# A change to a kernel

A Trainium2 kernel in raw Bass. Each change is traced through the code before it is run; then its result is given, and at the end why.

## The inputs

From the reference program:

~~~python
kernel_name = 'mk_sandwich_d1_jaxref_r4_d6cbc8'
~~~

The reference program's inputs, by name, type and shape:

~~~text
L0_attn_x: float32 [4, 1024, 256]
L0_attn_W_in: float32 [512, 256]
L0_attn_conv_w: float32 [256, 3]
L0_attn_W_x: float32 [96, 256]
L0_attn_W_dt: float32 [256, 64]
L0_attn_b_dt: float32 [256]
L0_attn_A_log: float32 [256, 16]
L0_attn_D_param: float32 [256]
L0_attn_W_C: float32 [256, 16]
L0_attn_W_out: float32 [256, 256]
L0_ffn_gate_w: float32 [8, 256]
L0_ffn_W1: float32 [8, 256, 1024]
L0_ffn_b1: float32 [8, 1024]
L0_ffn_W2: float32 [8, 1024, 256]
L0_ffn_b2: float32 [8, 256]
L0_ffn_sW1: float32 [256, 1024]
L0_ffn_sb1: float32 [1024]
L0_ffn_sW2: float32 [1024, 256]
L0_ffn_sb2: float32 [256]
~~~

## The kernel

This version passes the check below.

~~~python
import concourse.bass as bass
from concourse import mybir
from contextlib import ExitStack
T, D, F, E, NB, TB = 4096, 256, 1024, 8, 4, 1024
NTOK = T // 128
ROWS = 256
NTILE = (2 * T + E * (ROWS - 1)) // ROWS
NCOL = NTILE * ROWS // 128
CI, CT, CO, CM8, CTH, CTI, CMH, CEP, CP, CR, CV = 0, 128, 256, 384, 392, 408, 448, 456, 457, 458, 586
CW = 650
class Queues:
    ENGINES = ("tensor", "vector", "scalar", "gpsimd", "sync")
    def __init__(self, sem):
        self.items = {e: [] for e in self.ENGINES}
        self.sems = {e: sem("s_" + e) for e in self.ENGINES}
        self.count = {e: 0 for e in self.ENGINES}
    def op(self, engine, fn, *after):
        self.count[engine] += 1
        self.items[engine].append((fn, after, self.sems[engine], 1))
        return (self.sems[engine], self.count[engine], engine)
    def bare(self, engine, fn, *after):
        self.items[engine].append((fn, after, None, 0))
    def dma(self, engine, lane, fn, *after):
        lane.count += 16
        self.items[engine].append((fn, after, lane.sem, 16))
        return (lane.sem, lane.count, lane.sem)
    def play(self, engine, eng):
        seen = {}
        for fn, after, sem, n in self.items[engine]:
            for s, value, key in after:
                if seen.get(key, 0) < value:
                    eng.wait_ge(s, value)
                    seen[key] = value
            i = fn(eng)
            if sem:
                i.then_inc(sem, n)
class Lane:
    def __init__(self, sem):
        self.sem, self.count = sem, 0
class Ring:
    def __init__(self, bufs):
        self.bufs, self.free, self.at = bufs, [() for _ in bufs], -1
        self.held = set()
    def take(self):
        assert len(self.held) < len(self.bufs)
        self.at = (self.at + 1) % len(self.bufs)
        while self.at in self.held:
            self.at = (self.at + 1) % len(self.bufs)
        self.held.add(self.at)
        return self.at, self.bufs[self.at], self.free[self.at]
    def give(self, i, *after):
        self.held.discard(i)
        self.free[i] = after
def build(nc, x, W_inT, conv_w, W_xT, W_dtT, b_dt, A_log, D_param, W_CT, W_outT, gate_wT,
          W1, b1, W2, b2, sW1, sb1, sW2, sb2, cst, sel, out):
    f32, bf16, i32, u32 = mybir.dt.float32, mybir.dt.bfloat16, mybir.dt.int32, mybir.dt.uint32
    ALU, ACT, AX = mybir.AluOpType, mybir.ActivationFunctionType, mybir.AxisListType
    x1_d = nc.dram_tensor("x1_d", [T, D], f32, kind="Internal").ap()
    xn_d = nc.dram_tensor("xn_d", [T, D], f32, kind="Internal").ap()
    sh_d = nc.dram_tensor("sh_d", [T, D], f32, kind="Internal").ap()
    z_d = nc.dram_tensor("z_d", [2 * T, D], f32, kind="Internal").ap()
    ctx = ExitStack()
    with ctx:
        def sb(name, shape, dt=f32):
            return ctx.enter_context(nc.sbuf_tensor(name, shape, dt))
        def sem(name):
            return ctx.enter_context(nc.semaphore(name))
        lanes = {}
        def lane(name):
            if name not in lanes:
                lanes[name] = Lane(sem("l_" + name))
            return lanes[name]
        q = Queues(sem)
        op, dma = q.op, q.dma
        C = sb("C", [128, CW])
        SEL = sb("SEL", [96, 16], bf16)
        ident, tri, ones = C[:, CI:CI + 128], C[:, CT:CT + 128], C[:, CO:CO + 128]
        iom8, thr, tidx = C[:, CM8:CM8 + 8], C[:, CTH:CTH + 16], C[:, CTI:CTI + NTILE]
        mhalf, eps, prow = C[:, CMH:CMH + 8], C[:, CEP:CEP + 1], C[:, CP:CP + 1]
        i128, vtok = C[:, CR:CR + 128], C[:, CV:CV + 64]
        wxz = sb("wxz", [128, 2, 512])
        wx = sb("wx", [128, 2, 176])
        wdc = sb("wdc", [80, 256])
        wout = sb("wout", [128, 2, 256])
        wg = sb("wg", [128, 2, 8])
        cw = sb("cw", [128, 2, 3])
        bdt = sb("bdt", [128, 2])
        nea = sb("nea", [128, 2, 16])
        Dp = sb("Dp", [128, 2])
        s1 = sb("s1", [128, 2, F])
        s2 = sb("s2", [128, 8, D])
        sb1t = sb("sb1t", [128, 8])
        sb2t = sb("sb2t", [128, D])
        lg = sb("lg", [128, NTOK, 8])
        wts = sb("wts", [128, 2, NTOK])
        texp = sb("texp", [128, NTILE], i32)
        idg = sb("idg", [128, NCOL], i32)
        ids = sb("ids", [128, NCOL], i32)
        stats2 = [sb(f"stats{i}", [128, 8, 6]) for i in range(2)]
        mv2 = [sb(f"mv{i}", [128, 8, 2]) for i in range(2)]
        rs2 = [sb(f"rs{i}", [128, 8]) for i in range(2)]
        nm2 = [sb(f"nm{i}", [128, 8]) for i in range(2)]
        ARENA = 45060
        arena = sb("arena", [128, ARENA])
        at = [0]
        def cut(n):
            at[0] += n
            assert at[0] <= ARENA, at[0]
            return arena[:, at[0] - n:at[0]]
        PSUM = ctx.enter_context(nc.psum_tensor("psum", [128, 8 * 512], f32))
        PS = [PSUM[:, 512 * i:512 * i + 512] for i in range(8)]
        def load(dst, src, name="w"):
            return dma("sync", lane(name), lambda e: e.dma_start(dst, src))
        def rows8(a):
            return a.rearrange("(j p) d -> p j d", p=128)
        ringN = Ring([cut(2048).rearrange("p (c t) -> p c t", c=2) for _ in range(2)])
        hT = cut(2048).rearrange("p (f t) -> p f t", f=8)
        ringO = Ring([cut(512).rearrange("p (j d) -> p j d", j=2) for _ in range(2)])
        kept = at[0]
        ringX1 = Ring([cut(512).rearrange("p (j d) -> p j d", j=2) for _ in range(2)])
        TA = cut(2052)
        TBb = cut(2048)
        xnb = TA[:, 0:2048].rearrange("p (j d) -> p j d", j=8)
        xcp = TA.rearrange("p (c t) -> p c t", c=2)
        btmp = [TA[0:96, 0:1024], TA[0:96, 1024:2048]]
        xnT = TBb.rearrange("p (c t) -> p c t", c=2)
        spt = xnT
        xs, dts = [[cut(2048).rearrange("p (c t) -> p c t", c=2) for _ in range(2)] for _ in range(2)]
        us = cut(2048).rearrange("p (c t) -> p c t", c=2)
        zsl = [cut(2048).rearrange("p (j d) -> p j d", j=8) for _ in range(2)]
        dcb = [cut(1024) for _ in range(2)]
        bst = [cut(512).bitcast(bf16) for _ in range(2)]
        ringA = Ring([cut(1024) for _ in range(4)])
        ringS = Ring([cut(1024) for _ in range(7)])
        PA, PB = cut(2048), cut(2048)
        yb = PA.rearrange("p (c t) -> p c t", c=2)
        gb = nb = PB.rearrange("p (j d) -> p j d", j=8)
        gen = Ring(PS[4:8])
        bbr = Ring([PSUM[:, 0:1024], PSUM[:, 1024:2048]])
        st = {"ln": 0, ("ln", 0): (), ("ln", 1): (), "TA": (), "TB": (), "PA": (), "PB": (), "hT": (), "u": [(), ()]}
        R = {}
        x_t = {}
        def load_x(b):
            for h in range(4):
                x_t[b, h] = dma("sync", lane(f"x{h}"), lambda e, h=h: e.dma_start(
                    xnb[:, 2 * h:2 * h + 2, :], rows8(x[b])[:, 2 * h:2 * h + 2, :]), *st["TA"])
        load_x(0)
        load(C[:, :], cst)
        load(cw[:, :, :], conv_w.rearrange("(c p) k -> p c k", p=128))
        t_c = load(wxz[:, :, :], W_inT.rearrange("(c p) e -> p c e", p=128))
        z_wx = op("gpsimd", lambda e: e.memset(wx[:, :, :], 0.0))
        wxv = W_xT.rearrange("(c p) e -> p c e", p=128)
        pieces = [(0, 0, 64), (64, 80, 16)] + [(80 + 32 * g, 64, 16) for g in range(3)]
        for to, fr, n in pieces:
            t_wx = dma("sync", lane("wx"), lambda e, to=to, fr=fr, n=n: e.dma_start(
                wx[:, :, to:to + n], wxv[:, :, fr:fr + n]), z_wx)
        load(wdc[0:64, :], W_dtT, "v")
        load(wdc[64:80, :], W_CT, "v")
        load(bdt[:, :], b_dt, "v")
        load(nea[:, :, :], A_log.rearrange("(c p) n -> p c n", p=128), "v")
        load(SEL[:, :], sel, "v")
        load(Dp[:, :], D_param, "v")
        load(wout[:, :, :], W_outT.rearrange("(c p) e -> p c e", p=128), "v")
        t_v = load(wg[:, :, :], gate_wT.rearrange("(c p) e -> p c e", p=128), "v")
        load(s1[:, :, :], sW1.rearrange("(c p) f -> p c f", p=128), "s")
        load(s2[:, :, :], sW2.rearrange("(c p) h -> p c h", p=128), "s")
        load(sb1t[:, :], sb1, "s")
        t_s = load(sb2t[:, :], sb2.unsqueeze(0).to_broadcast([128, D]), "s")
        def exp_ln():
            q.bare("scalar", lambda e: e.preload_act_table_set("natural_log_exp_and_others"))
        exp_ln()
        t_ea = op("scalar", lambda e: e.activation(nea[:, :, :], nea[:, :, :], ACT.Exp), t_v)
        t_nea = op("gpsimd", lambda e: e.tensor_scalar(
            nea[:, :, :], nea[:, :, :], -1.0, None, ALU.mult), t_ea)
        def layernorm(src, dst, w, *ready, free=(), both=False):
            u = st["ln"] = (st["ln"] + 1) % 2
            stats, mv, rs, nm = stats2[u], mv2[u], rs2[u], nm2[u]
            for j in range(8):
                t = op("vector", lambda e, j=j: e.bn_stats(stats[:, j, :], src(j)), *ready[j])
            for j in range(8):
                t = op("vector", lambda e, j=j: e.bn_aggr(mv[:, j, :], stats[:, j, :]), t, *st["ln", u])
            t = op("vector", lambda e: e.tensor_scalar(rs[:, :], mv[:, :, 1], eps, None, ALU.add), t)
            t = op("gpsimd", lambda e: e.tensor_tensor(rs[:, :], rs[:, :], mhalf, ALU.pow), t)
            yield
            t = op("vector", lambda e: e.scalar_tensor_tensor(
                nm[:, :], mv[:, :, 0], -1.0, rs[:, :], ALU.mult, ALU.mult), t)
            for j in range(8):
                if both and j % 2:
                    w.append(op("vector", lambda e, j=j: e.tensor_scalar(
                        dst(j), src(j), rs[:, j:j + 1], nm[:, j:j + 1], ALU.mult, ALU.add), t, *free))
                    continue
                w.append(op("scalar", lambda e, j=j: e.activation(
                    dst(j), src(j), ACT.Identity, bias=nm[:, j:j + 1], scale=rs[:, j:j + 1]), t, *free))
            st["ln", u] = tuple(w[-2:])
            yield
            yield
        def transposed(src, dst, after, free, w):
            def out(i, ps, h, c, t):
                t = op("scalar", lambda e: e.copy(dst[:, c, 512 * h:512 * h + 512], ps), t, *free)
                gen.give(i, t)
                w[h].append(t)
            held = None
            for h in range(2):
                w.append([])
                for c in range(2):
                    i, ps, fr = gen.take()
                    for j in range(4):
                        t = op("tensor", lambda e, j=j, c=c, h=h, ps=ps: e.transpose(
                            ps[:, 128 * j:128 * j + 128], src(4 * h + j)[:, 128 * c:128 * c + 128],
                            ident), t_c, after[4 * h + j], *fr)
                    if held:
                        out(*held)
                    held = (i, ps, h, c, t)
                    yield
            out(*held)
            yield
        def prep_a(b):
            r = R[b] = {"xt": [], "a": []}
            w, xt, a = [], r["xt"], r["a"]
            yield from layernorm(lambda j: xnb[:, j, :], lambda j: xnb[:, j, :], w,
                                 *[(x_t[b, j // 2], t_c) for j in range(8)], both=b == 0)
            yield from transposed(lambda j: xnb[:, j, :], xnT, w, st["TB"], xt)
            a += [op("gpsimd", lambda e: e.memset(xcp[:, :, 0:1], 0.0), xt[1][1]),
                  op("gpsimd", lambda e: e.memset(xcp[:, :, 1025:1026], 0.0), xt[1][1])]
            for c in range(2):
                for h in range(2):
                    i, ps, fr = gen.take()
                    for k in range(2):
                        t = op("tensor", lambda e, c=c, h=h, k=k, ps=ps: e.matmul(
                            ps, wxz[:, k, 128 * c:128 * c + 128],
                            xnT[:, k, 512 * h:512 * h + 512], start=k == 0, stop=k == 1), *xt[h], *fr)
                    t = op("scalar", lambda e, c=c, h=h, ps=ps: e.copy(
                        xcp[:, c, 1 + 512 * h:513 + 512 * h], ps), t, xt[1][1])
                    gen.give(i, t)
                    a.append(t)
                    yield
        def prep_b(b):
            p, r = b % 2, R[b]
            xt, a = r["xt"], r["a"]
            cv, txs = [], []
            def conv(c):
                t = op("vector", lambda e: e.tensor_scalar(
                    xs[p][:, c, :], xcp[:, c, 1:1025], cw[:, c, 1:2], None, ALU.mult), *a[0:2], *a[2 + 2 * c:4 + 2 * c],
                    *st.get(f"xs{p}", ()))
                t = op("vector", lambda e: e.scalar_tensor_tensor(
                    xs[p][:, c, :], xcp[:, c, 0:1024], cw[:, c, 0:1], xs[p][:, c, :], ALU.mult, ALU.add), t)
                cv.append(op("vector", lambda e: e.scalar_tensor_tensor(
                    xs[p][:, c, :], xcp[:, c, 2:1026], cw[:, c, 2:3], xs[p][:, c, :], ALU.mult, ALU.add), t))
            def gate():
                for g in range(4):
                    i, ps, fr = gen.take()
                    for j in range(2):
                        for k in range(2):
                            t = op("tensor", lambda e, g=g, j=j, k=k, ps=ps: e.matmul(
                                ps[:, 256 * j:256 * j + 256], xnT[:, k, 128 * (2 * g + j):128 * (2 * g + j) + 128],
                                wxz[:, k, 256:512], start=k == 0, stop=k == 1), *xt[1], *fr)
                    z = op("scalar", lambda e, g=g, ps=ps: e.copy(
                        zsl[p][:, 2 * g:2 * g + 2, :], ps), t, *st.get(f"zs{p}", ()))
                    gen.give(i, z)
                    if g % 2 == 0:
                        conv(g // 2)
                    yield
                st["TB"] = (t,)
                r["z"] = z
            yield from gate()
            for c in range(2):
                txs.append(op("scalar", lambda e, c=c: e.activation(
                    xs[p][:, c, :], xs[p][:, c, :], ACT.Silu), cv[c]))
            r["xs"] = txs[1]
            r["zs"] = op("scalar", lambda e: e.activation(zsl[p], zsl[p], ACT.Silu), r["z"])
            exp_ln()
            yield
            yield
            tdc, tb = [], []
            for h in range(2):
                sl = slice(512 * h, 512 * h + 512)
                i, ps, fr = gen.take()
                for k in range(2):
                    t = op("tensor", lambda e, sl=sl, k=k, ps=ps: e.matmul(
                        ps[0:80, :], wx[:, k, 0:80], xs[p][:, k, sl],
                        start=k == 0, stop=k == 1), *txs, t_wx, *fr)
                t = op("scalar", lambda e, sl=sl, ps=ps: e.copy(
                    dcb[p][0:80, sl], ps[0:80, :]), t, *st.get(f"dc{p}", ()))
                tdc.append(t)
                gen.give(i, t)
                yield
            r["dc"] = tdc[1]
            for h in range(2):
                sl = slice(512 * h, 512 * h + 512)
                i, ps, fr = gen.take()
                for k in range(2):
                    tm = op("tensor", lambda e, sl=sl, k=k, ps=ps: e.matmul(
                        ps[0:96, :], wx[:, k, 80:176], xs[p][:, k, sl],
                        start=k == 0, stop=k == 1), *fr)
                tm = op("scalar", lambda e, sl=sl, ps=ps: e.copy(btmp[0][:, sl], ps[0:96, :]), tm, *cv)
                gen.give(i, tm)
                tb.append(tm)
                yield
            t = op("vector", lambda e: e.tensor_copy(bst[p][0:96, :], btmp[0]), *tb, *st.get(f"bst{p}", ()))
            t = op("vector", lambda e: e.tensor_tensor(btmp[1], btmp[0], bst[p][0:96, :], ALU.subtract), t)
            t1 = op("vector", lambda e: e.tensor_copy(bst[p][0:64, :], btmp[1][0:64, :]), t)
            t = op("vector", lambda e: e.tensor_tensor(
                btmp[0][0:32, :], btmp[1][0:32, :], bst[p][0:32, :], ALU.subtract), t1)
            r["bst"] = op("vector", lambda e: e.tensor_copy(bst[p][0:32, :], btmp[0][0:32, :]), t)
            st["TA"] = (r["bst"],)
            if b + 1 < NB:
                load_x(b + 1)
            yield
            v, m = [], []
            for h in range(2):
                sl = slice(512 * h, 512 * h + 512)
                for c in range(2):
                    i, ps, fr = gen.take()
                    t = op("tensor", lambda e, c=c, sl=sl, ps=ps: e.matmul(
                        ps, wdc[0:64, 128 * c:128 * c + 128], dcb[p][0:64, sl],
                        start=True, stop=True), tdc[h], t_v, *fr)
                    u = op("scalar", lambda e, c=c, sl=sl, ps=ps: e.activation(
                        dts[p][:, c, sl], ps, ACT.Relu, bias=bdt[:, c:c + 1]),
                        t, *st.get(f"dt{p}", ()))
                    t = op("scalar", lambda e, c=c, sl=sl, ps=ps: e.activation(
                        spt[:, c, sl], ps, ACT.Abs, bias=bdt[:, c:c + 1]), t, *st["TB"])
                    gen.give(i, u, t)
                    v.append(t)
                    m.append(u)
                yield
            t = op("scalar", lambda e: e.activation(spt, spt, ACT.Exp, scale=-1.0), *v)
            t = op("scalar", lambda e: e.activation(spt, spt, ACT.Ln, bias=1.0), t)
            yield
            r["dt"] = op("vector", lambda e: e.scalar_tensor_tensor(
                dts[p], spt, 1e-5, dts[p], ALU.add, ALU.add), t, *m)
            st["TB"] = (r["dt"],)
            yield
        def scaled(b, c, engine):
            r, p = R[b], b % 2
            r["u", c] = op(engine, lambda e: e.tensor_tensor(
                us[:, c, :], dts[p][:, c, :], xs[p][:, c, :], ALU.mult), r["dt"], r["xs"], *st["u"][c])
        Y = []
        def yout():
            if not Y:
                return
            b, c, i_s, S0, t_sum = Y.pop()
            p, r = b % 2, R[b]
            for h in range(2):
                sl = slice(512 * h, 512 * h + 512)
                i, ps, fr = gen.take()
                tc = op("tensor", lambda e, sl=sl, ps=ps: e.matmul(
                    ps, wdc[64:80, 128 * c:128 * c + 128], dcb[p][64:80, sl],
                    start=True, stop=True), r["dc"], *fr)
                yield
                t = op("vector", lambda e, sl=sl, ps=ps: e.tensor_tensor(
                    yb[:, c, sl], S0[:, sl], ps, ALU.mult), t_sum, tc, *st["PA"])
                gen.give(i, t)
            ringS.give(i_s, t)
            st[f"dc{p}"] = (tc,)
            t = op("vector", lambda e: e.scalar_tensor_tensor(
                yb[:, c, :], xs[p][:, c, :], Dp[:, c:c + 1], yb[:, c, :], ALU.mult, ALU.add), t, r["xs"])
            if c == 1:
                r["y"] = t
                st[f"xs{p}"] = (t, r["u", 0], r["u", 1])
        AHEAD, YOUT = 3, 2
        def main(b):
            p, r = b % 2, R[b]
            bb_of, a_of = {}, {}
            def spread(k):
                i, bb, fr = bbr.take()
                n = k % 16
                for h in range(2):
                    t = op("tensor", lambda e, h=h: e.matmul(
                        bb[:, 512 * h:512 * h + 512], SEL[:, n:n + 1].to_broadcast([96, 128]),
                        bst[p][0:96, 512 * h:512 * h + 512], start=True, stop=True), r["bst"], t_v, *fr)
                bb_of[k] = (i, bb, t)
                st[f"bst{p}"] = (t,)
            def decay(k):
                i, A, fr = ringA.take()
                c, n = k // 16, k % 16
                t = op("scalar", lambda e: e.activation(
                    A, dts[p][:, c, :], ACT.Exp, scale=nea[:, c, n:n + 1]), r["dt"], t_nea, *fr)
                a_of[k] = (i, A, t)
                st[f"dt{p}"] = (t, r["u", 0], r["u", 1]) if k == 31 else ()
            spread(0)
            for k in range(AHEAD):
                decay(k)
            for k in range(32):
                c, n = k // 16, k % 16
                if k == 6:
                    scaled(b, 1, "gpsimd")
                if k + AHEAD < 32:
                    decay(k + AHEAD)
                if k < 31:
                    spread(k + 1)
                i, bb, t_b = bb_of[k]
                t = op("vector", lambda e, bb=bb, c=c: e.tensor_tensor(
                    bb, us[:, c, :], bb, ALU.mult), t_b, r["u", c])
                st["u"][c] = (t,)
                i_s, S, fs = ringS.take()
                ia, A, t_a = a_of[k]
                t_sc = op("vector", lambda e, A=A, bb=bb, S=S: e.tensor_tensor_scan(
                    S, A, bb, 0.0, ALU.mult, ALU.add), t_a, t, *fs)
                ringA.give(ia, t_sc)
                bbr.give(i, t_sc)
                if n == 0:
                    S0, i0, t_p = S, i_s, t_sc
                else:
                    t_p = op("gpsimd", lambda e, S=S, S0=S0: e.tensor_tensor(S0, S0, S, ALU.add), t_p, t_sc)
                    ringS.give(i_s, t_p)
                if n == 15:
                    Y.append((b, c, i0, S0, t_p))
                if n == YOUT:
                    ending = yout()
                if n >= YOUT:
                    next(ending, None)
                yield
        def post(b):
            p, r = b % 2, R[b]
            gt = []
            def gated(g, i, ps, t):
                t = op("vector", lambda e: e.tensor_tensor(
                    gb[:, 2 * g:2 * g + 2, :], zsl[p][:, 2 * g:2 * g + 2, :],
                    ps.rearrange("p (j d) -> p j d", j=2), ALU.mult), t, r["zs"], *st["PB"])
                gen.give(i, t)
                gt.extend([t, t])
            held = None
            for g in range(4):
                i, ps, fr = gen.take()
                for j in range(2):
                    for k in range(2):
                        t = op("tensor", lambda e, g=g, j=j, k=k, ps=ps: e.matmul(
                            ps[:, 256 * j:256 * j + 256], yb[:, k, 128 * (2 * g + j):128 * (2 * g + j) + 128],
                            wout[:, k, :], start=k == 0, stop=k == 1), r["y"], *fr)
                st["PA"] = (t,)
                if held:
                    gated(*held)
                held = (g, i, ps, t)
                yield
            gated(*held)
            st[f"zs{p}"] = r["gated"] = (gt[-1],)
            w = []
            yield from layernorm(lambda j: gb[:, j, :], lambda j: gb[:, j, :], w, *[(t,) for t in gt],
                                 both=b == NB - 1)
            ta = []
            for h in range(4):
                sl = slice(2 * h, 2 * h + 2)
                ix, X1, fx = ringX1.take()
                t_x = dma("sync", lane(f"X{ix}"), lambda e, X1=X1, sl=sl: e.dma_start(
                    X1, rows8(x[b])[:, sl, :]), *fx)
                ta.append(op("vector" if b == NB - 1 else "gpsimd", lambda e, sl=sl, X1=X1: e.tensor_tensor(
                    gb[:, sl, :], X1, gb[:, sl, :], ALU.add), *w[2 * h:2 * h + 2], t_x))
                ringX1.give(ix, ta[-1])
            o1 = dma("sync", lane("x1"), lambda e: e.dma_start(
                rows8(x1_d[TB * b:TB * (b + 1), :]), gb), ta[3])
            yield
            w = []
            yield from layernorm(lambda j: gb[:, j, :], lambda j: nb[:, j, :], w,
                                 *[(ta[j // 2],) for j in range(8)], free=(o1,),
                                 both=b == NB - 1)
            o2 = dma("sync", lane("xn"), lambda e: e.dma_start(
                rows8(xn_d[TB * b:TB * (b + 1), :]), nb), *w[6:8])
            r["stored"] = (o1, o2)
            xt = []
            i_n, nT, fn = ringN.take()
            yield from transposed(lambda j: nb[:, j, :], nT, w, fn, xt)
            r["nT"] = (i_n, nT, xt)
            st["PB"] = (o2, xt[1][1])
            i, ps, fr = gen.take()
            for j in range(8):
                for k in range(2):
                    t = op("tensor", lambda e, j=j, k=k, ps=ps: e.matmul(
                        ps[:, 8 * j:8 * j + 8], nT[:, k, 128 * j:128 * j + 128], wg[:, k, :],
                        start=k == 0, stop=k == 1), *xt[j // 4], *fr)
            t = op("scalar", lambda e, ps=ps: e.copy(
                lg[:, 8 * b:8 * b + 8, :], ps[:, 0:64].rearrange("p (j e) -> p j e", j=8)), t)
            gen.give(i, t)
            r["lg"] = t
            yield
        def shared(b):
            r = R[b]
            i_n, nT, nts = r["nT"]
            for g in range(4):
                xt, direct = nts[g // 2], "direct" in st
                fn = ACT.Gelu if direct else ACT.Identity
                hw = []
                def out(f, i, ps, t, fn=fn):
                    for a in range(2):
                        t = op("scalar", lambda e, a=a: e.activation(
                            hT[:, f + a, :], ps[:, 256 * a:256 * a + 256], fn,
                            bias=sb1t[:, f + a:f + a + 1]), t, *st["hT"])
                        hw.append(t)
                    gen.give(i, t)
                held = None
                for f in range(0, 8, 2):
                    i, ps, fr = gen.take()
                    for a in range(2):
                        for k in range(2):
                            t = op("tensor", lambda e, f=f + a, a=a, k=k, g=g, ps=ps: e.matmul(
                                ps[:, 256 * a:256 * a + 256], s1[:, k, 128 * f:128 * f + 128],
                                nT[:, k, 256 * g:256 * g + 256], start=k == 0, stop=k == 1), t_s, *xt, *fr)
                    if g == 3 and f == 6:
                        ringN.give(i_n, t, r["lg"])
                    if held:
                        out(*held)
                    held = (f, i, ps, t)
                    yield
                out(*held)
                if not direct:
                    hw = [op("scalar", lambda e: e.activation(hT, hT, ACT.Gelu), hw[7])] * 8
                    exp_ln()
                    yield True
                    yield True
                    yield True
                i, ps, fr = gen.take()
                for j in range(2):
                    for f in range(8):
                        t = op("tensor", lambda e, j=j, f=f, ps=ps: e.matmul(
                            ps[:, 256 * j:256 * j + 256], hT[:, f, 128 * j:128 * j + 128], s2[:, f, :],
                            start=f == 0, stop=f == 7), hw[f], *fr)
                        if f % 4 == 3:
                            yield
                st["hT"] = (t,)
                yield True
                io, O, fo = ringO.take()
                for j in range(2):
                    t2 = op("vector", lambda e, j=j, ps=ps, O=O: e.tensor_tensor(
                        O[:, j, :], sb2t[:, :], ps[:, 256 * j:256 * j + 256], ALU.add), t, t_s, *fo)
                gen.give(i, t2)
                o = dma("sync", lane(f"sh{io}"), lambda e, g=g, O=O: e.dma_start(
                    rows8(sh_d[TB * b + 256 * g:TB * b + 256 * g + 256, :]), O), t2)
                ringO.give(io, o)
                r.setdefault("sh", []).append(o)
        def chain(*gens):
            for g in gens:
                yield from g
        def part(side, n):
            for _ in range(n):
                if next(side, None):
                    break
        def experts():
            for b in range(NB - 1):
                while "lg" not in R.get(b, ()):
                    yield
                yield from shared(b)
        beside = experts()
        POST, PREP, NPOST, NPREP = 5, 9, 18, 17
        QUOTA = [0, 1, 2, 2]
        for _ in chain(prep_a(0), prep_b(0)):
            pass
        scaled(0, 0, "vector")
        for b in range(NB):
            ahead = prep_a(b + 1) if b + 1 < NB else iter(())
            late = prep_b(b + 1) if b + 1 < NB else iter(())
            behind = post(b - 1) if b else iter(())
            n_post = n_prep = 0
            for k, _ in enumerate(main(b)):
                if k >= POST:
                    want = -(-NPOST * (k + 1 - POST) // (31 - POST))
                    part(behind, want - n_post)
                    n_post = want
                if k < PREP:
                    part(ahead, 1)
                else:
                    part(ahead, 99)
                    while b and "gated" not in R[b - 1]:
                        part(behind, 1)
                    want = -(-NPREP * (k + 1 - PREP) // (31 - PREP))
                    part(late, want - n_prep)
                    n_prep = want
                part(beside, QUOTA[b])
            part(behind, 99)
            part(late, 99)
            if b + 1 < NB:
                scaled(b + 1, 0, "vector")
        for _ in yout():
            pass
        for _ in post(NB - 1):
            part(beside, 2)
        st["direct"] = True
        last = [(q.sems[e], q.count[e], e) for e in q.ENGINES if q.count[e]]
        for b in range(NB):
            last += list(R[b]["stored"])
        fill = chain(beside, shared(NB - 1))
        def filler(n):
            for _ in range(n):
                next(fill, None)
        at[0] = kept
        oh_at = at[0]
        OHp = cut(2 * 4096).rearrange("p (n m) -> p n m", m=128)
        OHq = cut(2 * 32 * NCOL).rearrange("p (n m) -> p n m", m=NCOL)
        rb = cut(256 * 12)
        at3 = [0]
        def r3(n=256):
            at3[0] += n
            return rb[:, at3[0] - n:at3[0]]
        def v3(a):
            return a.rearrange("p (j e) -> p j e", e=8)
        def over_e(a):
            return a.unsqueeze(2).to_broadcast([128, NTOK, 8])
        def over_j(a):
            return a.unsqueeze(1).to_broadcast([128, NTOK, 8])
        pr, oh1, oh2, eq, M, pre, tot, inc = (r3() for _ in range(8))
        mx, z, ix, m1, m2, cnt = (r3(32) for _ in range(6))
        nt, ts, te, bs = (r3(8) for _ in range(4))
        ntb = r3(128)
        te8 = cut(NTILE * 8)
        texf = cut(NTILE)
        posi, qi, pi = (cut(64).bitcast(i32) for _ in range(3))
        posf, qf, pf = cut(64), cut(64), cut(64)
        vt, ve, vi = cut(NCOL), cut(NCOL), cut(NCOL).bitcast(i32)
        def dve(fn, *after):
            return op("vector", fn, *after)
        t = dve(lambda e: e.reduce_max(mx, lg[:, :, :], axis=AX.X), *last)
        t = dve(lambda e: e.tensor_tensor(v3(pr), lg[:, :, :], over_e(mx), ALU.subtract), t)
        t = op("scalar", lambda e: e.activation(pr, pr, ACT.Exp), t)
        t = dve(lambda e: e.reduce_sum(z, v3(pr), axis=AX.X), t)
        t = dve(lambda e: e.reciprocal(z, z), t)
        t = dve(lambda e: e.tensor_tensor(v3(pr), v3(pr), over_e(z), ALU.mult), t)
        def best(oh, m, t):
            t = dve(lambda e: e.reduce_max(m, v3(pr), axis=AX.X), t)
            t = dve(lambda e: e.tensor_tensor(v3(eq), v3(pr), over_e(m), ALU.is_equal), t)
            t = dve(lambda e: e.tensor_tensor(v3(eq), v3(eq), over_j(iom8), ALU.mult), t)
            t = dve(lambda e: e.tensor_reduce(ix, v3(eq), axis=AX.X, op=ALU.min), t)
            return dve(lambda e: e.tensor_tensor(v3(oh), over_e(ix), over_j(iom8), ALU.is_equal), t)
        t = best(oh1, m1, t)
        t = dve(lambda e: e.scalar_tensor_tensor(pr, oh1, -2.0, pr, ALU.mult, ALU.add), t)
        t = best(oh2, m2, t)
        t_m = dve(lambda e: e.tensor_tensor(M, oh1, oh2, ALU.add), t)
        FILL = 6
        filler(8)
        op("tensor", lambda e: e.matmul(PS[0][:, 0:256], tri, M, start=True, stop=True), t_m, *last)
        t = op("tensor", lambda e: e.matmul(PS[1][:, 0:256], ones, M, start=True, stop=True), t_m)
        t = dve(lambda e: e.tensor_copy(tot, PS[1][:, 0:256]), t)
        dve(lambda e: e.tensor_copy(pre, PS[0][:, 0:256]))
        for x8 in range(8):
            t2 = dve(lambda e, x8=x8: e.tensor_tensor_scan(
                v3(inc)[:, :, x8], ones[:, 0:NTOK], v3(tot)[:, :, x8], 0.0, ALU.mult, ALU.add), t)
        t = dve(lambda e: e.tensor_copy(cnt[:, 0:8], v3(inc)[:, NTOK - 1, :]), t2)
        nt3 = ntb.rearrange("p (e i) -> p e i", i=16)
        t = dve(lambda e: e.tensor_tensor(nt3, cnt[:, 0:8].unsqueeze(2).to_broadcast([128, 8, 16]),
                                          thr.unsqueeze(1).to_broadcast([128, 8, 16]), ALU.is_gt), t)
        t = dve(lambda e: e.reduce_sum(nt, nt3, axis=AX.X), t)
        t_te = dve(lambda e: e.tensor_tensor_scan(te, ones[:, 0:8], nt, 0.0, ALU.mult, ALU.add), t)
        te3 = te8.rearrange("p (i e) -> p i e", e=8)
        t8 = dve(lambda e: e.tensor_tensor(te3, tidx.unsqueeze(2).to_broadcast([128, NTILE, 8]),
                                           te.unsqueeze(1).to_broadcast([128, NTILE, 8]), ALU.is_ge), t_te)
        t = dve(lambda e: e.tensor_tensor(ts, te, nt, ALU.subtract), t_te)
        t8 = dve(lambda e: e.reduce_sum(texf, te3, axis=AX.X), t8)
        t = dve(lambda e: e.tensor_scalar(bs, ts, float(ROWS), None, ALU.mult), t)
        t_ex = dve(lambda e: e.tensor_scalar(texp[:, :], texf, 7.0, None, ALU.min), t8)
        t2 = dve(lambda e: e.tensor_tensor(pre, pre, inc, ALU.add), t2)
        t2 = dve(lambda e: e.tensor_tensor(pre, pre, tot, ALU.subtract), t2)
        t = dve(lambda e: e.tensor_tensor(v3(pre), v3(pre), over_j(bs), ALU.add), t, t2)
        for k, oh in enumerate((oh1, oh2)):
            t1 = dve(lambda e, oh=oh: e.tensor_tensor(oh, oh, pre, ALU.mult), t)
            t1 = dve(lambda e, k=k, oh=oh: e.reduce_sum(posf[:, 32 * k:32 * k + 32], v3(oh), axis=AX.X), t1)
        t = dve(lambda e: e.tensor_copy(posi, posf), t1)
        tq = dve(lambda e: e.tensor_scalar(qi, posi, 7, None, ALU.logical_shift_right), t)
        tp = dve(lambda e: e.tensor_scalar(pi, posi, 127, None, ALU.bitwise_and), t)
        tq = dve(lambda e: e.tensor_copy(qf, qi), tq)
        tp = dve(lambda e: e.tensor_copy(pf, pi), tp)
        TAB = PS[2][:, 0:NCOL]
        for h in range(4):
            sl = slice(16 * h, 16 * h + 16)
            t = dve(lambda e, sl=sl: e.tensor_tensor(
                OHq[:, sl, :], qf[:, sl].unsqueeze(2).to_broadcast([128, 16, NCOL]),
                i128[:, 0:NCOL].unsqueeze(1).to_broadcast([128, 16, NCOL]), ALU.is_equal), tq)
            t1 = dve(lambda e, sl=sl: e.tensor_tensor(
                OHp[:, sl, :], pf[:, sl].unsqueeze(2).to_broadcast([128, 16, 128]),
                i128.unsqueeze(1).to_broadcast([128, 16, 128]), ALU.is_equal), tp)
            t = dve(lambda e, sl=sl: e.tensor_tensor(
                OHq[:, sl, :], OHq[:, sl, :], vtok[:, sl].unsqueeze(2).to_broadcast([128, 16, NCOL]), ALU.mult), t)
            filler(FILL)
            for n in range(16 * h, 16 * h + 16):
                t2 = op("tensor", lambda e, n=n: e.matmul(
                    TAB, OHp[:, n, :], OHq[:, n, :], start=n == 0, stop=n == 63), t, t1)
        t = dve(lambda e: e.tensor_scalar(vt, TAB, float(2 * T), None, ALU.add), t2)
        t_v2 = dve(lambda e: e.tensor_copy(ids[:, :], vt), t)
        t_idg = dve(lambda e: e.tensor_scalar(idg[:, :], ids[:, :], T - 1, None, ALU.bitwise_and), t_v2)
        t = dve(lambda e: e.tensor_tensor(z, m1, m2, ALU.add))
        t = dve(lambda e: e.reciprocal(z, z), t)
        dve(lambda e: e.tensor_tensor(wts[:, 0, :], m1, z, ALU.mult), t)
        t_w = dve(lambda e: e.tensor_tensor(wts[:, 1, :], m2, z, ALU.mult), t)
        routing_end = at[0]
        w1v = W1.rearrange("e (c p) f -> e p c f", p=128)
        w2v = W2.rearrange("e (c p) h -> e p c h", p=128)
        NW = 2
        ringW = Ring([(cut(2048).rearrange("p (c f) -> p c f", c=2),
                       cut(2048).rearrange("p (c h) -> p c h", c=8), cut(8), cut(256)) for _ in range(NW)])
        ringG = Ring([cut(512).rearrange("p (j d) -> p j d", j=2) for _ in range(3)])
        ringX = Ring([cut(512).rearrange("p (c t) -> p c t", c=2) for _ in range(2)])
        ringH = Ring([cut(2048).rearrange("p (f t) -> p f t", f=8) for _ in range(2)])
        ringY = Ring([cut(512).rearrange("p (j d) -> p j d", j=2) for _ in range(3)])
        pX, pH, pY = Ring(PS[0:2]), Ring(PS[3:6]), Ring(PS[6:8])
        table = [(q.sems["vector"], q.count["vector"], "vector")]
        regs = {}
        def read(i):
            def fn(e):
                regs[i] = e.value_load(texp[0:1, i:i + 1], min_val=0, max_val=E - 1)
                return e.dma_start(Ws[i][1][0], w1v[bass.ds(regs[i], 1)].squeeze(0))
            return fn
        def piece(i, n, src):
            return lambda e: e.dma_start(Ws[i][1][n], src(regs[i]))
        Ws, G, XT = {}, {}, {}
        def weights(i):
            iw, W, fw = ringW.take()
            Ws[i] = (iw, W)
            ln = lane(f"W{iw}")
            dma("sync", ln, read(i), t_ex, *fw, *table, *last)
            dma("sync", ln, piece(i, 1, lambda v: w2v[bass.ds(v, 1)].squeeze(0)))
            dma("sync", ln, piece(i, 2, lambda v: b1[bass.ds(v, 1)].squeeze(0)))
            Ws[i] += (dma("sync", ln, piece(i, 3, lambda v: b2[bass.ds(v, 1)].to_broadcast([128, D]))),)
        def gather(i):
            ig, g, fg = ringG.take()
            for j in range(2):
                t = dma("gpsimd", lane(f"G{ig}"), lambda e, g=g, j=j: e.indirect_dma_start(
                    g[:, j, :], None, xn_d,
                    bass.IndirectOffsetOnAxis(ap=idg[:, 2 * i + j:2 * i + j + 1].bitcast(u32), axis=0)),
                    t_idg, *fg, *table, *last)
            G[i] = (ig, g, t)
        def turn(i):
            ig, g, t_g = G[i]
            ix_, ps, fr = pX.take()
            for c in range(2):
                for j in range(2):
                    t = op("tensor", lambda e, c=c, j=j, ps=ps, g=g: e.transpose(
                        ps[:, 256 * c + 128 * j:256 * c + 128 * j + 128], g[:, j, 128 * c:128 * c + 128],
                        ident), t_g, *done, *fr)
            ringG.give(ig, t)
            ixs, xT, fx = ringX.take()
            t_x = op("vector", lambda e, ps=ps, xT=xT: e.tensor_copy(
                xT, ps.rearrange("p (c t) -> p c t", c=2)), t, *fx)
            pX.give(ix_, t_x)
            XT[i] = (ixs, xT, t_x)
        for i in range(min(NW, NTILE)):
            weights(i)
        for i in range(3):
            gather(i)
        for _ in fill:
            pass
        done = [(q.sems[e], q.count[e], e) for e in ("tensor", "scalar", "vector")]
        turn(0)
        scat = []
        for i in range(NTILE):
            iw, (w1, w2, bb1, bb2), t_wt = Ws[i]
            ixs, xT, t_x = XT[i]
            ih, h, fh = ringH.take()
            hw = []
            for f in range(0, 8, 2):
                ip, ps, fr = pH.take()
                for a in range(2):
                    for k in range(2):
                        t = op("tensor", lambda e, f=f + a, a=a, k=k, ps=ps, w1=w1, xT=xT: e.matmul(
                            ps[:, 256 * a:256 * a + 256], w1[:, k, 128 * f:128 * f + 128], xT[:, k, :],
                            start=k == 0, stop=k == 1), t_x, t_wt, *fr)
                for a in range(2):
                    t2 = op("scalar", lambda e, f=f + a, a=a, ps=ps, h=h, bb1=bb1: e.activation(
                        h[:, f, :], ps[:, 256 * a:256 * a + 256], ACT.Gelu, bias=bb1[:, f:f + 1]), t, t_wt, *fh)
                    hw.append(t2)
                pH.give(ip, t2)
            ringX.give(ixs, t)
            if i + 1 < NTILE:
                turn(i + 1)
            ip, ps, fr = pY.take()
            for j in range(2):
                for f in range(8):
                    t = op("tensor", lambda e, j=j, f=f, ps=ps, h=h, w2=w2: e.matmul(
                        ps[:, 256 * j:256 * j + 256], h[:, f, 128 * j:128 * j + 128], w2[:, f, :],
                        start=f == 0, stop=f == 7), hw[f], *fr)
            ringH.give(ih, t)
            iy, y, fy = ringY.take()
            for j in range(2):
                t2 = op("vector", lambda e, j=j, ps=ps, y=y, bb2=bb2: e.tensor_tensor(
                    y[:, j, :], bb2, ps[:, 256 * j:256 * j + 256], ALU.add), t, t_wt, *fy)
            pY.give(ip, t2)
            ringW.give(iw, t2, t)
            if i + 3 < NTILE:
                gather(i + 3)
            for j in range(2):
                o = dma("gpsimd", lane(f"Y{iy}"), lambda e, i=i, j=j, y=y: e.indirect_dma_start(
                    z_d, bass.IndirectOffsetOnAxis(ap=ids[:, 2 * i + j:2 * i + j + 1].bitcast(u32), axis=0),
                    y[:, j, :], None, bounds_check=2 * T - 1, oob_is_err=False), t2, t_v2)
            ringY.give(iy, o)
            scat = (scat + [o])[-3:]
            if i + NW < NTILE:
                weights(i + NW)
        at[0] = oh_at
        ringL = Ring([tuple(cut(2048).rearrange("p (j d) -> p j d", j=8) for _ in range(2)) for _ in range(NB)])
        assert at[0] <= routing_end
        at[0] = routing_end
        Zs = [tuple(cut(512).rearrange("p (j d) -> p j d", j=2) for _ in range(2)) for _ in range(4 * NB)]
        routed = [(q.sems[e], q.count[e], e) for e in ("tensor", "scalar", "vector")]
        Lb = {}
        for b in range(NB):
            Lb[b] = ringL.take()
        def load_l(b):
            il, (XX, S), fl = Lb[b]
            rows = slice(TB * b, TB * (b + 1))
            dma("sync", lane(f"L{il}"), lambda e, rows=rows, S=S: e.dma_start(
                S, rows8(sh_d[rows, :])), *done, *R[b]["sh"], *fl)
            Lb[b] += (dma("sync", lane(f"L{il}"), lambda e, rows=rows, XX=XX: e.dma_start(
                XX, rows8(x1_d[rows, :])), *R[b]["stored"], *fl),)
        for b in range(NB):
            load_l(b)
        t_zs = []
        for n, Z in enumerate(Zs):
            for k in range(2):
                r0 = T * k + 256 * n
                t_z = dma("sync", lane(f"Z{n}"), lambda e, k=k, Z=Z, r0=r0: e.dma_start(
                    Z[k], rows8(z_d[r0:r0 + 256, :])), *scat, *last, *routed)
            t_zs.append(t_z)
        def finish(b, norm, w):
            il, (XX, S), fl, t_l = Lb[b]
            for _ in norm:
                pass
            outs = []
            for h in range(4):
                sl = slice(2 * h, 2 * h + 2)
                t = dve(lambda e, sl=sl: e.tensor_tensor(
                    XX[:, sl, :], XX[:, sl, :], S[:, sl, :], ALU.add), *w[2 * h:2 * h + 2], t_l)
                outs.append(dma("sync", lane(f"out{h}"), lambda e, sl=sl: e.dma_start(
                    rows8(out[b])[:, sl, :], XX[:, sl, :]), t))
            ringL.give(il, *outs)
        held = None
        for b in range(NB):
            il, (XX, S), fl, t_l = Lb[b]
            sw = []
            for g in range(4):
                Z, t_z = Zs[4 * b + g], t_zs[4 * b + g]
                for j in range(2 * g, 2 * g + 2):
                    n = 8 * b + j
                    for k in range(2):
                        t = dve(lambda e, j=j, n=n, k=k, S=S, Z=Z: e.scalar_tensor_tensor(
                            S[:, j, :], Z[k][:, j % 2, :], wts[:, k, n:n + 1], S[:, j, :], ALU.mult, ALU.add),
                            t_z, t_l, t_w, *([t] if k else []))
                    sw.append((t,))
            w = []
            norm = layernorm(lambda j, S=S: S[:, j, :], lambda j, S=S: S[:, j, :], w, *sw, both=b == NB - 1)
            next(norm)
            if held:
                finish(*held)
            held = (b, norm, w)
        finish(*held)
        block = ctx.enter_context(nc.Block())
        @block.tensor
        def _(eng):
            q.play("tensor", eng)
        @block.vector
        def _(eng):
            q.play("vector", eng)
        @block.scalar
        def _(eng):
            q.play("scalar", eng)
        @block.gpsimd
        def _(eng):
            q.play("gpsimd", eng)
        @block.sync
        def _(eng):
            q.play("sync", eng)
            for ln in lanes.values():
                eng.wait_ge(ln.sem, ln.count)
def kernel(**inputs):
    import numpy as np
    import concourse.bacc as bacc
    from concourse import mybir as mb
    from concourse.bass_utils import run_bass_kernel_spmd as run
    import ml_dtypes
    def a(name):
        return np.ascontiguousarray(inputs[name])
    def t(name):
        return np.ascontiguousarray(np.asarray(inputs[name]).T)
    def cols(name):
        return np.ascontiguousarray(np.asarray(inputs[name]).reshape(-1, 128).T)
    cst = np.zeros((128, CW), np.float32)
    cst[:, CI:CI + 128] = np.eye(128)
    cst[:, CT:CT + 128] = np.triu(np.ones((128, 128)), 1)
    cst[:, CO:CO + 128] = 1.0
    cst[:, CM8:CM8 + 8] = np.arange(8) - 8.0
    cst[:, CTH:CTH + 16] = np.arange(16) * float(ROWS)
    cst[:, CTI:CTI + NTILE] = np.arange(NTILE)
    cst[:, CMH:CMH + 8] = -0.5
    cst[:, CEP] = 1e-5
    cst[:, CP] = np.arange(128)
    cst[:, CR:CR + 128] = np.arange(128)
    cst[:, CV:CV + 64] = np.arange(64) * 128.0 + np.arange(128)[:, None] - 2.0 * T
    sel = np.zeros((96, 16), ml_dtypes.bfloat16)
    for g in range(3):
        sel[32 * g:32 * g + 16] = np.eye(16)
    A, Fp = "L0_attn_", "L0_ffn_"
    arrays = {
        "x": a(A + "x"), "W_inT": t(A + "W_in"), "conv_w": a(A + "conv_w"), "W_xT": t(A + "W_x"),
        "W_dtT": t(A + "W_dt"), "b_dt": cols("L0_attn_b_dt"), "A_log": a(A + "A_log"), "D_param": cols("L0_attn_D_param"),
        "W_CT": t(A + "W_C"), "W_outT": t(A + "W_out"), "gate_wT": t(Fp + "gate_w"),
        "W1": a(Fp + "W1"),
        "b1": np.ascontiguousarray(np.asarray(inputs[Fp + "b1"]).reshape(E, 8, 128).transpose(0, 2, 1)),
        "W2": a(Fp + "W2"), "b2": a(Fp + "b2"), "sW1": a(Fp + "sW1"),
        "sb1": cols("L0_ffn_sb1"),
        "sW2": a(Fp + "sW2"), "sb2": a(Fp + "sb2"),
        "cst": cst, "sel": sel,
    }
    nc = bacc.Bacc("TRN2", target_bir_lowering=False, num_devices=1)
    aps = {n: nc.dram_tensor(n, v.shape, mb.dt.from_np(v.dtype), kind="ExternalInput").ap()
           for n, v in arrays.items()}
    out = nc.dram_tensor("out", (NB, TB, D), mb.dt.float32, kind="ExternalOutput").ap()
    build(nc, out=out, **aps)
    r = run(nc, [arrays], core_ids=[0])
    return r.results[0]["out"]
~~~

## The check

Each version is built for the chip and then run in the instruction-level simulator with its race detector on. The run must end, and the outputs must be finite and agree with the reference within bounds. A version can fail by a data race, a semaphore race, a deadlock, NaN or inf, wrong values, a read of memory that it has not written, or a refusal by the build. The simulator fills memory that was never written with NaN and refuses most reads of bytes that still belong to an earlier tile. The race detector takes semaphore waits and drains, with what follows from them, as order. Queue order serves between TensorE's matmuls and transposes, except in the row-tile case below; on another engine it does not order a compute instruction's write after an earlier compute instruction's read, whatever the distance. It also counts as data races, when nothing orders them, two engines on one PSUM bank and 32-partition quadrant, reads included; two matmuls from different row tiles of one tiling mode into one bank and quadrant; and two Pool instructions in which different Q7 cores both read or both write the same 16 partitions, the cores being counted from each operand's start partition. A wait on an engine's compute instruction covers its earlier compute instructions. Most reads of SBUF or PSUM bytes last written under another tensor's name are refused, padding included.

## Change 1, to the kernel above

~~~diff
--- before.py
+++ after.py
@@ -185,13 +185,13 @@
             t = op("vector", lambda e: e.scalar_tensor_tensor(
                 nm[:, :], mv[:, :, 0], -1.0, rs[:, :], ALU.mult, ALU.mult), t)
             for j in range(8):
-                if both and j % 2:
+                if both and j // 2 % 2:
                     w.append(op("vector", lambda e, j=j: e.tensor_scalar(
                         dst(j), src(j), rs[:, j:j + 1], nm[:, j:j + 1], ALU.mult, ALU.add), t, *free))
                     continue
                 w.append(op("scalar", lambda e, j=j: e.activation(
                     dst(j), src(j), ACT.Identity, bias=nm[:, j:j + 1], scale=rs[:, j:j + 1]), t, *free))
-            st["ln", u] = tuple(w[-2:])
+            st["ln", u] = tuple(w[-4:])
             yield
             yield
         def transposed(src, dst, after, free, w):
@@ -454,7 +454,7 @@
                                  *[(ta[j // 2],) for j in range(8)], free=(o1,),
                                  both=b == NB - 1)
             o2 = dma("sync", lane("xn"), lambda e: e.dma_start(
-                rows8(xn_d[TB * b:TB * (b + 1), :]), nb), *w[6:8])
+                rows8(xn_d[TB * b:TB * (b + 1), :]), nb), *w[4:8])
             r["stored"] = (o1, o2)
             xt = []
             i_n, nT, fn = ringN.take()
@@ -728,6 +728,16 @@
                 xT, ps.rearrange("p (c t) -> p c t", c=2)), t, *fx)
             pX.give(ix_, t_x)
             XT[i] = (ixs, xT, t_x)
+        top, at[0] = at[0], 0
+        DG = [cut(128) for _ in range(kept // 128)]
+        at[0] = top
+        DG += [cut(128) for _ in range(2 * NTOK - len(DG))]
+        t_dg = {}
+        def diagonal(m):
+            k, n = m % 2, m // 2
+            t_dg[m] = op("vector", lambda e: e.tensor_scalar(
+                DG[m], ident, wts[:, k, n:n + 1], None, ALU.mult), t_w, *done, *last,
+                *[t for b in range(NB) for t in R[b]["sh"]])
         for i in range(min(NW, NTILE)):
             weights(i)
         for i in range(3):
@@ -770,6 +780,8 @@
                     y[:, j, :], bb2, ps[:, 256 * j:256 * j + 256], ALU.add), t, t_wt, *fy)
             pY.give(ip, t2)
             ringW.give(iw, t2, t)
+            for m in range(2 * i, min(2 * i + 2, 2 * NTOK)):
+                diagonal(m)
             if i + 3 < NTILE:
                 gather(i + 3)
             for j in range(2):
@@ -805,10 +817,12 @@
                 t_z = dma("sync", lane(f"Z{n}"), lambda e, k=k, Z=Z, r0=r0: e.dma_start(
                     Z[k], rows8(z_d[r0:r0 + 256, :])), *scat, *last, *routed)
             t_zs.append(t_z)
-        def finish(b, norm, w):
+        def finish(b, norm, w, banks):
             il, (XX, S), fl, t_l = Lb[b]
             for _ in norm:
                 pass
+            for g in range(4):
+                ringB.give(banks[g][0], *w[2 * g:2 * g + 2])
             outs = []
             for h in range(4):
                 sl = slice(2 * h, 2 * h + 2)
@@ -817,25 +831,31 @@
                 outs.append(dma("sync", lane(f"out{h}"), lambda e, sl=sl: e.dma_start(
                     rows8(out[b])[:, sl, :], XX[:, sl, :]), t))
             ringL.give(il, *outs)
+        ringB = Ring(PS)
         held = None
         for b in range(NB):
             il, (XX, S), fl, t_l = Lb[b]
-            sw = []
+            sw, banks = [], []
             for g in range(4):
                 Z, t_z = Zs[4 * b + g], t_zs[4 * b + g]
-                for j in range(2 * g, 2 * g + 2):
-                    n = 8 * b + j
-                    for k in range(2):
-                        t = dve(lambda e, j=j, n=n, k=k, S=S, Z=Z: e.scalar_tensor_tensor(
-                            S[:, j, :], Z[k][:, j % 2, :], wts[:, k, n:n + 1], S[:, j, :], ALU.mult, ALU.add),
-                            t_z, t_l, t_w, *([t] if k else []))
-                    sw.append((t,))
+                ib, ps, fr = ringB.take()
+                banks.append((ib, ps))
+                for j in range(2):
+                    m = 2 * (8 * b + 2 * g + j)
+                    o = ps[:, 256 * j:256 * j + 256]
+                    op("tensor", lambda e, o=o, j=j, g=g, S=S: e.matmul(
+                        o, ident, S[:, 2 * g + j, :], start=True, stop=False), t_l, *fr, *routed)
+                    op("tensor", lambda e, o=o, j=j, m=m, Z=Z: e.matmul(
+                        o, DG[m], Z[0][:, j, :], start=False, stop=False), t_z, t_dg[m])
+                    t = op("tensor", lambda e, o=o, j=j, m=m, Z=Z: e.matmul(
+                        o, DG[m + 1], Z[1][:, j, :], start=False, stop=True), t_z, t_dg[m + 1])
+                sw += [(t,), (t,)]
             w = []
-            norm = layernorm(lambda j, S=S: S[:, j, :], lambda j, S=S: S[:, j, :], w, *sw, both=b == NB - 1)
+            norm = layernorm(lambda j, B=banks: B[j // 2][1][:, 256 * (j % 2):256 * (j % 2) + 256], lambda j, S=S: S[:, j, :], w, *sw, both=b == NB - 1)
             next(norm)
             if held:
                 finish(*held)
-            held = (b, norm, w)
+            held = (b, norm, w, banks)
         finish(*held)
         block = ctx.enter_context(nc.Block())
         @block.tensor
~~~

### Trace

1. The hunks, in order.
- `layernorm`: with `both`, the vector share becomes j = 2, 3, 6, 7 instead of odd j; `st["ln", u]` keeps four tokens.
- `post`: the `xn` store waits `w[4:8]`.
- `DG`: 64 blocks of 128 floats, some from arena offset 0, the rest after `ringY`; `diagonal(m)` writes one with a vector `tensor_scalar`.
- Tile loop: two `diagonal` calls per tile, capped at 64.
- `finish`: takes `banks` and gives each back to `ringB` with `w[2g:2g+2]`.
- Final combine: 128 vector multiply-adds into S become, per token block, three fp32 matmuls into half a PSUM bank; the norm reads PSUM and writes S.

2. Does any consumer of `w` still assume odd/even engines? With `both`, w[0], w[1], w[4], w[5] are scalar and w[2], w[3], w[6], w[7] vector. The old `w[-2:]` would be vector only; `w[-4:]` holds both engines, so `bn_aggr` overwriting `mv` still waits for scalar's reads of `nm` and `rs`. `o2` waits w[5] and w[7], covering all eight. `ta` takes w[2h:2h+2], a whole single-engine pair. `transposed` takes `after[4 * h + j]` singly. Closed.

3. Arena sums, in floats. `kept` = 2·2048 + 2048 + 2·512 = 7168, so 7168 // 128 = 56 blocks fill 0..7168 exactly, and 8 remain. NTILE = 10232 // 256 = 39, NCOL = 78. From 7168: OHp 8192 → 15360; OHq 64·78 = 4992 → 20352; rb 3072 → 23424; te8 312, texf 39 → 23775; six cuts of 64 → 24159; three of 78 → 24393 = `routing_end`. ringW 2·4360 → 33113; ringG → 34649; ringX → 35673; ringH → 39769; ringY → 41305; DG tail 1024 → 42329, below 45060.

4. Are the DG blocks overwritten before their matmuls? `ringL` runs 7168..23552. `Zs` runs 24393 + 16·1024 = 40777, below the tail's start 41305. DG[0..55] lie below 7168, where nothing is cut again. Not overwritten.

5. Do the DG writes race with older users of 0..7168, namely ringN, hT and ringO? nT and hT are written by scalar and read by tensor (hT also by scalar). `done` is taken after `for _ in fill`, which drains `shared(NB - 1)`, and `diagonal` is first called in the tile loop, so the name is bound and both counts cover those uses. ringO is written by vector and read by the `sh` stores; every token of `R[b]["sh"]` is in the wait list. Stores on one `sh` lane are serial, because the O buffer's next write waits `fo`, so a wait on an intermediate value has one meaning. Ordered.

6. Can these waits deadlock? Vector's first `diagonal` stands after tile 0's bias adds. It needs the `sh` stores on sync, the last of them queued after `weights(0)` and `weights(1)`; those wait `t_ex`, `table` and `last`, all earlier vector or drained work. `weights(2)`, which needs tile 0's results, is queued after the stores. No cycle.

7. Are all diagonals made, with the right weights? i = 0 gives m = 0, 1; i = 15 gives 30, 31; i = 31 gives 62, 63; later ranges are empty. m = 2n + k takes `wts[:, k, n:n + 1]` after `t_w`. The combine uses m = 2(8b + 2g + j): b = 0, g = 0, j = 0 gives 0 and 1; b = 2, g = 1, j = 1 gives n = 19, m = 38, 39; the last n = 31 gives 62, 63. `Zs[4b + g]` holds rows 256(4b + g) onward, whose half j is token block 8b + 2g + j. A diagonal is its own transpose, so `lhsT.T @ rhs` scales each partition. The sum is S + w0·Z0 + w1·Z1. The off-diagonal zeros meet Z rows from all partitions, but each of the 2T rows is scattered once, so those are finite as before.

8. Accumulation bits. The j = 1 group's `start=True` clears bits for the whole bank. The Trainium skill's PSUM page says this would spoil a group still open; here j = 0's three matmuls are issued and complete first, and clearing leaves data intact. Within a group the first matmul sets its 256 columns, and the next two add. One output is 256 fp32 columns, so both halves fit one 2 KiB bank. Closed.

9. Bank reuse. b = 0 takes banks 0..3 and b = 1 takes 4..7, eight held. `finish` for b = 0 runs inside b = 1's trip and gives four back, so b = 2 takes 0..3. b = 3 takes 4..7 after `finish` of b = 1. No assert fires. First uses wait `routed`, covering the tile loop's readers and writers of all PS banks. Reuse waits w[2g:2g+2]; those follow `nm`, which follows `pow`, which follows all `bn_aggr` and `bn_stats`, so both kinds of reader are behind the wait. `finish` runs out `norm` before giving, so `w` is full.

10. Do scalar and vector meet in one bank? The skill's PSUM page makes read against read a collision too. In b = 3, scalar reads banks 4 and 6 (j = 0, 1, 4, 5) and vector reads 5 and 7. The earlier `bn_stats` reads finish before the chain releases scalar. Scalar normalises b = 1 from 4..7, and vector's `bn_stats` of b = 2 reads 0..3. Tensor refilling bank 4 for b = 3 waits b = 1's own w tokens. No shared bank; the old odd/even split would have shared them.

11. In-place S. The identity matmul reads S after `t_l`, which is the second load on lane L and thus the full count of both. The norm writes S after the chain through `bn_stats(j)`, each waiting its bank's last matmul, so S is never overwritten under a read. `finish` adds XX after its w pair and `t_l`.

12. What did the removed vector ops' waits order? `stats` is rewritten two norms later; the read by `bn_aggr` is followed by the `rs` op, which waits the last `bn_aggr` on vector's own semaphore, so that order stands. `t_z` and `t_w` now reach tensor directly and through `t_dg`.

13. Operands. Vector and scalar may read fp32 from PSUM; each norm instruction has one PSUM tensor input, and dst is SBUF. `diagonal` is an SBUF op with a [128, 1] pointer. Matmul inputs are fp32 SBUF. The new lambdas in the combine bind S, Z, o, j, m, g by default arguments; `B=banks` keeps each block's own list. The fp32 products match the kind already used throughout.

14. Weighing. No fault was found. The riskiest access is `diagonal` writing over the buffers of the shared expert, closed by `t_w, *done, *last` plus all `sh` tokens. Next is the last block's two-engine read of PSUM, closed by `j // 2 % 2`. The forecast is that the version passes.

Verdict before the run: it passes the check (chance of passing: 92 in 100).

### Result

The version passed the check.

## Why change 1 passed

A near version failed with a data race:

~~~text
RaceCondition: Single-core race (core 0)
READ(arena) without proper synchronization with prior op WRITE(arena) which is Activation instruction #431, but this READ is only synchronized with Activation instructions through #423. The current op is SDMA packets on HWDGE queue of SP (qSPDynamicHW) engines 0,1,2,3,4,5,6,7,8,9,10,11,12,13,14,15 (#68 on engine 0).
Prior Instruction I-6383 : ACT Activation wait:S[l_x1]>=128 out=[dt.float32@arena_set+43012:[[45060, 128], [1, 256]]] in=[dt.float32@arena_set+43012:[[45060, 128], [1, 256]], dt.float32@nm0_set:[[8, 128], [1, 1]], dt.float32@rs0_set:[[8, 128], [1, 1]], 0] func=ActivationFunctionType.Identity  update:S[s_scalar]++1
[cut]
~~~

From that version to this one:

~~~diff
--- before.py
+++ after.py
@@ -455,5 +455,5 @@
                                  both=b == NB - 1)
             o2 = dma("sync", lane("xn"), lambda e: e.dma_start(
-                rows8(xn_d[TB * b:TB * (b + 1), :]), nb), *w[6:8])
+                rows8(xn_d[TB * b:TB * (b + 1), :]), nb), *w[4:8])
             r["stored"] = (o1, o2)
             xt = []
~~~

The easiest place to break was the `xn` store in `post`. In the last block `both` is true. With `if both and j // 2 % 2`, ScalarE writes blocks 0, 1, 4 and 5 of `nb`, and VectorE writes 2, 3, 6 and 7. The last two tokens, `w[6:8]`, are then both VectorE's, so nothing in them covers ScalarE. The passing version waits `*w[4:8]`. Its `w[5]` is ScalarE's last write and `w[7]` is VectorE's, and by the check's rule a wait on an engine's compute instruction covers its earlier compute instructions.

The near version differs only in keeping `*w[6:8]`. Its message names an SP-queue DMA reading `arena` against Activation #431, with ScalarE order known only through #423. The output `arena_set+43012` is the start of `PB`, so it is block 0 of `nb`. The wait `S[l_x1]>=128` fits the last block: lane `x1` carries four `x` loads and four `x1_d` stores, 8 × 16 = 128. The deciding rule, that a read must be ordered after each engine's writes, comes from the check and the message.

The former odd/even split made `w[6:8]` one token per engine, which is what protected the same line before. In the combine, the pairwise split also keeps ScalarE and VectorE in different PSUM banks during the last normalisation.

On a chip. No chip run of this version is shown, and a pass in the simulator leaves that open.

The trace in hindsight. The forecast was right. Step 2 decided it for the store: "`o2` waits w[5] and w[7], covering all eight", which is the line the near version lacks. Step 10 closed the PSUM bank question, and steps 4 to 6 the diagonals. Step 1 miscounts the removed work: the old loops over b, g, j and k give 4 · 4 · 2 · 2 = 64 vector multiply-adds, not 128; no later step rests on that figure. The recount agrees: 24393, 41305 and 42329 for the arena, 40777 for the end of `Zs`, m = 38 for n = 19. The pass settles, for the simulator, the open risks over the `DG` region, bank reuse and the waits on the `sh` stores. Step 14 ranked `diagonal` as riskiest and did not name the store, though step 2 had closed it. No step rested on left-out lines.

To carry over. When a change redistributes a list of writes between two engines, recheck every consumer that waits on a slice of the token list: its waits and drains, with what follows from them, must still cover the last write of each engine that wrote the bytes.
